# A change to a kernel

A Trainium2 kernel in raw Bass. Each change is traced through the code before it is run; then its result is given, and at the end why.

## The inputs

From the reference program:

~~~python
kernel_name = 'mk_conv_attn_hybrid_d2_conv_nchw256_r4_20bed1'
~~~

The reference program's inputs, by name, type and shape:

~~~text
x: float32 [8, 64, 16, 16]
L0_conv_w_reduce: float32 [16, 64]
L0_conv_b_reduce: float32 [16]
L0_conv_w_span: float32 [144, 16]
L0_conv_b_span: float32 [144]
L1_attn_att_w: float32 [192]
L1_attn_z_w: float32 [64, 128]
L1_attn_z_b: float32 [64]
L1_attn_r_w: float32 [64, 128]
L1_attn_r_b: float32 [64]
L1_attn_f_w: float32 [64, 128]
L1_attn_f_b: float32 [64]
L1_ffn_router_w: float32 [8, 64]
L1_ffn_w1: float32 [8, 682, 64]
L1_ffn_w2: float32 [8, 64, 682]
L1_ffn_w3: float32 [8, 682, 64]
~~~

## The kernel

This version passes the check below. Parts that the changes do not touch are left out, as marked.

~~~python
from contextlib import ExitStack
import numpy as np
import concourse.bass as bass
from concourse import mybir
F32 = mybir.dt.float32
BF16 = mybir.dt.bfloat16
I32 = mybir.dt.int32
U32 = mybir.dt.uint32
ALU = mybir.AluOpType
ACT = mybir.ActivationFunctionType
AX_X = mybir.AxisListType.X
P = 128
B, C, IMG = 8, 64, 16
PX = IMG * IMG
BLOCKS = B // 2
TOK = 2 * PX
TILES = TOK // P
HID = C // 4
TAPS, PADW = 9, IMG + 2
EXPERTS, HMOE, TOPK = 8, 682, 2
CHUNKS = -(-HMOE // P)
UPW, DNW = CHUNKS * P, CHUNKS * C
WIDE = UPW + DNW
TOKENS = BLOCKS * TOK
REGION = TOKENS // P
LISTED = TOKENS * TOPK // P + EXPERTS - 1
LONG = (LISTED - EXPERTS) // 2
SHORT = LISTED - 2 * LONG
SLOTS = LONG + SHORT
SPARE_TILE = EXPERTS * REGION
XS_TILES = SPARE_TILE + SHORT + 1
XS_ROWS = XS_TILES * P
ROWS = 2 * P
ROW = C + 2
GATE, DEST = C, C + 1
PAIRS = TOKENS * TOPK
YS_ROWS = PAIRS + XS_ROWS
WRING, XRING, HRING, YRING = 8, 8, 6, 4
FIRST_WEIGHTS = 3
PAIRS_UP = CHUNKS // 2
FILLS = 4
TAP_PAIRS = dict(A=(0, 1), B=(3, 4), C=(6, 7), D=(2, 5), E=(8,))
KM_BANK = dict(A=0, B=1, C=2, D=0, E=1)
PROD_AT = dict(A=0, B=2, C=4, D=6, E=8)
WIDTHS = dict(pairavg=P, wred=P, bred=1, ident=P, atts=1, attb=1, gw_rf=P, gw_z=C, b_rf=1, b_z=1, foldh=C,
              fold=C, rw=EXPERTS, iota=EXPERTS, tri=C, ones=C, ebase=TILES * EXPERTS // 2,
              limits=EXPERTS * REGION, slots=SLOTS, pairs2=SLOTS, one16=2 * EXPERTS, hop=2 * EXPERTS, next_e=2 * EXPERTS)
AT_COL, PACKED = {}, 0
for _name, _width in WIDTHS.items():
    AT_COL[_name] = slice(PACKED, PACKED + _width)
    PACKED += _width
EARLY = AT_COL["atts"].start
WARM_FIRST, WARM_LAST, WARM_END = 7, 40, 32
FRONT_PE = """gna_0 early_6 hid_0 early_2 tx_0 kmAB_0 gna_1 kmCD_0 ttA_0 ttB_0 kmE_0 ttD_0 hid_1 ttC_0 ttE_0 kmAB_1 tx_1 hid_2
kmCD_1 ttB_1 kmE_1 ttC_1 ttA_1 ttD_1 hid_3 ttE_1 n1T_0 kmAB_2 tx_2 S0_0 S1_0 ttB_2 kmCD_2 n1T_1 kmE_2 ttA_2
ttD_2 ttC_2 PT1_0 ttE_2 kmAB_3 PT0_0 S1_1 S0_1 U0_0 kmCD_3 U1_0 PT1_1 tx_3 kmE_3 RF_0 ttB_3 Z_0 PT0_1 n1T_2
ttA_3 ttC_3 ttD_3 ttE_3 fo_0 S0_2 U0_1 S1_2 U1_1 RF_1 n2T_0 Z_1 PT0_2 lg_0 PT1_2 U0_2 U1_2 rkb_0 rka_0 fo_1 RF_2
n1T_3 Z_2 S0_3 S1_3 fo_2 late_2 n2T_1 lg_1 PT0_3 rkb_1 U0_3 rka_1 late_5 PT1_3 late_2 U1_3 RF_3 n2T_2 Z_3 lg_2
late_4 rkb_2 fo_3 rka_2 late_14 n2T_3 lg_3 late_4 rkb_3 rka_3""".split()
FRONT_DVE = """gnm_0 gnv_0 xn_0 gnm_1 tpA_0 gnv_1 tpB_0 tpD_0 xn_1 tpC_0 tpE_0 xn_2 xn_3 st1_0 tpA_1 tpB_1 mv1_0 ve1_0 tpC_1
tpD_1 n1_0 tpE_1 st1_1 mv1_1 ve1_1 tpA_2 tpB_2 n1_1 mx1_0 mx0_0 tpD_2 tpC_2 nm1_0 tpE_2 nm0_0 tpA_3 tpB_3 st1_2
mx1_1 mx0_1 mv1_2 ve1_2 nm1_1 tpD_3 nm0_1 n1_2 tpE_3 tpC_3 mix_0 t2_0 st2_0 mx0_2 mv2_0 ve2_0 st1_3 mx1_2 n2_0
nm0_2 mv1_3 nm1_2 ve1_3 mix_1 top_0 oh_0 gsh_0 n1_3 gt_0 t2_1 pos_0 st2_1 mv2_1 ve2_1 mix_2 mx0_3 n2_1 t2_2
mx1_3 st2_2 nm0_3 top_1 gsh_1 oh_1 mv2_2 gt_1 pos_1 ve2_2 nm1_3 n2_2 top_2 mix_3 gsh_2 oh_2 gt_2 pos_2 t2_3
st2_3 mv2_3 ve2_3 n2_3 top_3 oh_3 gsh_3 gt_3 pos_3""".split()
FRONT_ACT = """hidr_0 hidr_1 ttok_0 hidr_2 hidr_3 ttok_1 q_0 k_0 ex1_0 ex0_0 q_1 k_1 pe1_0 ttok_2 pe0_0 ex1_1 ex0_1 ue_0 pe1_1
trf_0 tz_0 pe0_1 q_2 k_2 ttok_3 ex0_2 ue_1 ex1_2 trf_1 n2e_0 tz_1 pe0_2 pe1_2 gex_0 ue_2 trf_2 q_3 k_3 tz_2
ex0_3 n2e_1 ex1_3 pe0_3 gex_1 pe1_3 ue_3 trf_3 n2e_2 tz_3 gex_2 n2e_3 gex_3""".split()
FRONT_POOL = """gnp_0 gnp_1 pow1_0 pow1_1 pow1_2 pow2_0 pow1_3 sc0_0 pow2_1 sc1_0 sc2_0 sc3_0 sc0_1 pow2_2 sc1_1 sc2_1 sc3_1
sc0_2 pow2_3 sc1_2 sc2_2 sc3_2 sc0_3 sc1_3 sc2_3 sc3_3""".split()
BANK = dict(gna=7, hid=7, lg=7, rkb=7, tx=3, n1T=4, U0=4, fo=4, n2T=4, S0=5, PT0=5, RF=5, S1=6, PT1=6, Z=6)
READ_BY = dict(gna="gn_avg", hid="hidr", lg="top", rkb="pos", tx="ttok", n1T="k", U0="ue", fo="t2", n2T="n2e", S0="ex0",
               PT0="pe0", RF="trf", S1="ex1", PT1="pe1", Z="tz")
def stage_of(token):
    name, n = token.rsplit("_", 1)
    return name, int(n)
def build(nc, x, packed, wspan, wall, fill, out):
    with ExitStack() as ctx:
        def sb(name, shape, dt=F32, at=ctx):
            return at.enter_context(nc.sbuf_tensor(name, shape, dt))
        bank = [ctx.enter_context(nc.psum_tensor(f"bank{i}", [P, 512], F32)) for i in range(8)]
        par = sb("par", [P, PACKED])
        cols = {name: par[:, at] for name, at in AT_COL.items()}
        ident = cols["ident"]
        tri, ones, ebase = (cols[k].bitcast(BF16) for k in ("tri", "ones", "ebase"))
        span_sb = sb("span_sb", [P, TAPS * P])
        wbuf = sb("wbuf", [P, WRING, WIDE])
# ... lines 88 to 105 left out
        ln_ve = sb("ln_ve", [P, 2, BLOCKS, TILES])
        ln_rs = sb("ln_rs", [P, 2, BLOCKS, TILES])
        n1 = sb("n1", [P, BLOCKS, TILES, 2, C])
        nmx = sb("nmx", [P, BLOCKS, 2, 2])
        ssum = sb("ssum", [P, BLOCKS, 2, 2])
        rsum = sb("rsum", [P, BLOCKS, 2, 2])
        t2 = sb("t2", [P, BLOCKS, TILES, C])
        xrow = sb("xrow", [P, BLOCKS, TILES, TOPK, ROW])
        rmax = sb("rmax", [P, BLOCKS, TILES, EXPERTS])
        ridx = sb("ridx", [P, BLOCKS, TILES, EXPERTS], U32)
        oh = sb("oh", [P, BLOCKS, TILES, TOPK, EXPERTS], BF16)
        both = sb("both", [P, BLOCKS, TILES, EXPERTS], BF16)
        rex = sb("rex", [P, BLOCKS, TILES, EXPERTS])
        rz = sb("rz", [P, BLOCKS, 4, TILES])
        pick = sb("pick", [P, BLOCKS, TILES * TOPK, EXPERTS])
        pos = sb("pos", [P, BLOCKS, TILES * TOPK], U32)
        over = sb("over", [1, EXPERTS, REGION])
        tiles_of = sb("tiles_of", [1, EXPERTS])
        pairs_of = sb("pairs_of", [1, EXPERTS])
        entries = sb("entries", [1, 2, EXPERTS])
        moved = sb("moved", [1, 2 * EXPERTS + 1])
        upto = sb("upto", [1, 2 * EXPERTS])
        hops = sb("hops", [1, 2, 2 * EXPERTS])
        first2 = sb("first2", [1, SLOTS])
        first = sb("first", [1, SLOTS])
        passed = sb("passed", [1, SLOTS, 2 * EXPERTS])
        passed_x = sb("passed_x", [1, 2, SLOTS, 2 * EXPERTS])
        s_sum = sb("s_sum", [1, 2, SLOTS])
        table = sb("table", [1, 2, SLOTS], I32)
        front = ExitStack()
        prod = sb("prod", [P, BLOCKS, TAPS, PX], at=front)
        qT = sb("qT", [P, BLOCKS, TOK], at=front)
        kT = sb("kT", [P, BLOCKS, TOK], at=front)
        prob = sb("prob", [P, BLOCKS, 2, 2, PX], at=front)
        probT = sb("probT", [P, BLOCKS, 2, 2, PX], at=front)
        rf = sb("rf", [P, BLOCKS, TOK], at=front)
        mixed = sb("mixed", [P, BLOCKS, TOK], at=front)
        n2T = sb("n2T", [C, BLOCKS, TOK], at=front)
        front.close()
        xsl = sb("xsl", [P, XRING, 2, ROW])
        xT = sb("xT", [P, 2, ROWS])
        hbuf = sb("hbuf", [P, HRING, 2 * ROWS])
        ysb = sb("ysb", [P, 2, ROWS])
        yrow = sb("yrow", [P, YRING, 2, C])
        yfin = sb("yfin", [P, BLOCKS, 2, TOPK, 2, C])
        y_out = sb("y_out", [P, BLOCKS, PX])
        xs = nc.dram_tensor("xs", (XS_ROWS, ROW), F32).ap()
        ys = nc.dram_tensor("ys", (YS_ROWS, C), F32).ap()
        stages = """gn_stats gn_means gn_sums gn_avg gn_d gn_d2 gn_var gn_rstd gn_bias xn hid hidr kmAB kmCD kmE
        tpA tpB tpC tpD tpE tT ttok st1 mv1 ve1 pow1 n1 n1T q k S0 S1 mx0 mx1 ex0 ex1 rs0 rs1 nm0 nm1 PT0 PT1
        pe0 pe1 U0 U1 ue RF Z trf tz mix fo t2 st2 mv2 ve2 pow2 n2 n2T n2e lg max top oh0 both rka pick pos gsh gex
        rz0 rz1 rz2 rz3 gt""".split()
        others = """early_in late_in span_in fill_in pads_zero half_set ones_set dest_set half_b scattered totals over busy_set table_in tiles_of pairs_of entries moved
        moved_zero upto hops first2 first passed passed_x s_sum table T_ready xT_ready up_ready silu_ready h_ready down_done ysb_ready
        tok_ready gated ys_in fin_ready out_ready stored""".split()
        S = {n: ctx.enter_context(nc.semaphore(n)) for n in stages + others}
        x_in = [ctx.enter_context(nc.semaphore(f"x_in{p}")) for p in range(BLOCKS)]
        w_in = [ctx.enter_context(nc.semaphore(f"w_in{i}")) for i in range(WRING)]
        xsl_in = [ctx.enter_context(nc.semaphore(f"xsl_in{i}")) for i in range(XRING)]
        ys_out = [ctx.enter_context(nc.semaphore(f"ys_out{i}")) for i in range(YRING)]
        fin_in = [ctx.enter_context(nc.semaphore(f"fin_in{p}")) for p in range(BLOCKS)]
        block = ctx.enter_context(nc.Block())
        def parts(s):
            return 2 if s < LONG else 1
        def ys_landed(s):
            return 16 * sum(parts(u) for u in range(s % YRING, s + 1, YRING))
        def column(i):
            return slice((i % 2 * 2 + i // 2) * P, (i % 2 * 2 + i // 2 + 1) * P)
        def window(n, k, two=None):
            at = xpad[:, n, k // 3:k // 3 + IMG, k % 3:k % 3 + IMG]
            if two is None:
                return at
            step = (two // 3 - k // 3) * PADW + two % 3 - k % 3
            return bass.AP(at.tensor, at.offset, [list(at.ap[0]), [step, 2], [PADW, IMG], [1, IMG]])
        @block.sync
        def _(sp):
            def load_x(p):
                sp.dma_start(xin[:, p, :], x[2 * p:2 * p + 2].rearrange("b c s -> (b c) s")).then_inc(x_in[p], 16)
            load_x(0)
            sp.dma_start(par[:, 0:EARLY], packed[:, 0:EARLY]).then_inc(S["early_in"], 16)
            for p in range(1, BLOCKS):
                load_x(p)
            sp.dma_start(span_sb[:], wspan).then_inc(S["span_in"], 16)
            sp.dma_start(par[:, EARLY:PACKED], packed[:, EARLY:PACKED]).then_inc(S["late_in"], 16)
            part = XS_ROWS // FILLS
            for i in range(FILLS):
                sp.dma_start(xs[i * part:(i + 1) * part, :], fill[i * part:(i + 1) * part, :]).then_inc(S["fill_in"], 16)
            def load_weights(s):
                e = sp.value_load(table[0:1, 1, s:s + 1], min_val=0, max_val=EXPERTS - 1)
                sp.dma_start(wbuf[:, s % WRING, :], wall[bass.ds(e, 1)].rearrange("e p c -> (e p) c")).then_inc(w_in[s % WRING], 16)
            def load_rows(s):
                if s >= XRING:
                    sp.wait_ge(ys_out[(s - XRING) % YRING], ys_landed(s - XRING))
                row = sp.value_load(table[0:1, 0, s:s + 1], min_val=0, max_val=(XS_TILES - 2) * P)
                if s == 0:
                    sp.wait_ge(S["scattered"], 16 * BLOCKS * TILES * TOPK)
                held = parts(s)
                sp.dma_start(xsl[:, s % XRING, 0:held].rearrange("p a c -> p (a c)"),
                             xs[bass.ds(row, held * P)].rearrange("(p a) c -> p (a c)", a=held)).then_inc(xsl_in[s % XRING], 16)
            sp.wait_ge(S["table"], 2)
            for s in range(FIRST_WEIGHTS):
                load_weights(s)
            load_rows(0)
            for s in range(1, SLOTS):
                load_rows(s)
                if FIRST_WEIGHTS + s - 1 < WRING:
                    load_weights(FIRST_WEIGHTS + s - 1)
                if WRING <= s:
                    sp.wait_ge(S["down_done"], CHUNKS // 2 * (s - WRING + 1))
                    load_weights(s)
            for i in range(YRING):
                sp.wait_ge(ys_out[i], ys_landed(max(range(i, SLOTS, YRING))))
            rows = ys[0:PAIRS].rearrange("(p n j) c -> n p (j c)", p=P, n=BLOCKS)
            for n in range(BLOCKS):
                sp.dma_start(yfin[:, n].rearrange("p h k b c -> p (h k b c)"), rows[n]).then_inc(fin_in[n], 16)
            for n in range(BLOCKS):
                sp.wait_ge(S["out_ready"], n + 1)
                sp.dma_start(out[2 * n:2 * n + 2].rearrange("b c s -> (b c) s"), y_out[:, n, :]).then_inc(S["stored"], 16)
            sp.wait_ge(S["stored"], 16 * BLOCKS)
        @block.gpsimd
        def _(pool):
            g = nc.gpsimd
            g.memset(xpad[:].rearrange("p a y x -> p (a y x)"), 0.0).then_inc(S["pads_zero"], 1)
            g.memset(minus_half[:], -0.5).then_inc(S["half_set"], 1)
            g.memset(moved[:], 0.0).then_inc(S["moved_zero"], 1)
            g.iota(xrow[:, :, :, :, DEST].rearrange("p n (h b) k -> p (n h) b k", b=2).bitcast(I32),
                   [[2 * TOPK, BLOCKS * 2], [1, 2], [2, TOPK]], base=0, channel_multiplier=BLOCKS * TILES * TOPK).then_inc(S["dest_set"], 1)
            pool.wait_ge(S["pads_zero"], 1)
            pool.wait_ge(S["half_set"], 1)
            pool.wait_ge(S["moved_zero"], 1)
            pool.wait_ge(S["dest_set"], 1)
            g.memset(kT[C:P].rearrange("p n s -> p (n s)"), 1.0).then_inc(S["ones_set"], 1)
            pool.wait_ge(S["ones_set"], 1)
            def front(name, n):
                if name == "gnp":
                    blocks = (slice(0, 1), slice(1, BLOCKS))[n]
                    pool.wait_ge(S["gn_var"], n + 1)
                    g.tensor_tensor(gn_rstd[:, blocks], gn_var[:, blocks], minus_half[:, 0:blocks.stop - blocks.start],
# ... lines 244 to 248 left out
                elif name[:2] == "sc":
                    t = int(name[2])
                    pool.wait_ge(S["n2"], n + 1)
                    pool.wait_ge(S["pos"], n + 1)
                    pool.wait_ge(S["gt"], n + 1)
                    if n == 0:
                        pool.wait_ge(S["fill_in"], 16 * FILLS)
                    for k in range(TOPK):
                        j = t * TOPK + k
                        g.indirect_dma_start(xs, bass.IndirectOffsetOnAxis(ap=pos[:, n, j:j + 1], axis=0),
                                             xrow[:, n, t, k, :], None).then_inc(S["scattered"], 16)
                else:
                    raise KeyError(name)
            for token in FRONT_POOL:
                front(*stage_of(token))
            for s in range(SLOTS):
                pool.wait_ge(S["gated"], s + 1)
                for a in range(parts(s)):
                    dest = xsl[:, s % XRING, a, DEST:DEST + 1].bitcast(U32)
                    g.indirect_dma_start(ys, bass.IndirectOffsetOnAxis(ap=dest, axis=0),
                                         yrow[:, s % YRING, a, :], None).then_inc(ys_out[s % YRING], 16)
        @block.scalar
        def _(act):
# ... lines 272 to 275 left out
            def front(name, n):
                if name == "hidr":
                    act.wait_ge(S["hid"], n + 1)
                    a.activation(hid[:, n, :], bank[7][:, 0:PX], ACT.Relu, bias=cols["bred"]).then_inc(S["hidr"], 1)
                elif name == "ttok":
                    act.wait_ge(S["tT"], n + 1)
                    a.copy(t_tok[:, n].rearrange("p t c -> p (t c)"), bank[3][:, 0:PX]).then_inc(S["ttok"], 1)
                elif name == "q":
                    if n == 0:
                        act.wait_ge(S["late_in"], 16)
                        a.mul(half_b[:], cols["b_rf"], 0.5).then_inc(S["half_b"], 1)
                    act.wait_ge(S["n1T"], n + 1)
                    a.activation(qT[:, n, :], bank[4][:], ACT.Identity, bias=cols["attb"], scale=cols["atts"]).then_inc(S["q"], 1)
                elif name == "k":
                    act.wait_ge(S["n1T"], n + 1)
# ... lines 291 to 309 left out
                elif name == "tz":
                    act.wait_ge(S["Z"], n + 1)
                    a.activation(kT[C:P, n, :], bank[6][C:P, :], ACT.Tanh, bias=cols["b_z"][C:P]).then_inc(S["tz"], 1)
                elif name == "n2e":
                    act.wait_ge(S["n2T"], n + 1)
                    a.copy(n2T[:, n, :], bank[4][0:C, :]).then_inc(S["n2e"], 1)
                elif name == "gex":
                    act.wait_ge(S["gsh"], n + 1)
                    a.activation(rex[:, n], rex[:, n], ACT.Exp).then_inc(S["gex"], 1)
                else:
                    raise KeyError(name)
            for token in FRONT_ACT:
                front(*stage_of(token))
            a.activation(spare_act[:], half_b[:], ACT.Silu)
            def take_x(s):
                act.wait_ge(S["T_ready"], s + 1)
                for h in range(2):
                    last = a.copy(xT[h * C:(h + 1) * C, s % 2, 0:parts(s) * P], bank[0][0:C, 0:parts(s) * P])
                last.then_inc(S["xT_ready"], 1)
            def take_y(s):
                act.wait_ge(S["down_done"], (s + 1) * PAIRS_UP)
                a.copy(ysb[:, s % 2, 0:parts(s) * P], bank[6][:, 0:parts(s) * P]).then_inc(S["ysb_ready"], 1)
            take_x(0)
            for s in range(SLOTS):
                for i in range(PAIRS_UP):
                    q = s * PAIRS_UP + i
                    act.wait_ge(S["up_ready"], q + 1)
                    if q >= HRING:
                        act.wait_ge(S["down_done"], q - HRING + 1)
                    wide2 = 2 * parts(s) * P
                    a.activation(hbuf[:, q % HRING, 0:wide2], bank[i][:, 0:wide2], ACT.Silu).then_inc(S["silu_ready"], 1)
                if s + 1 < SLOTS:
                    take_x(s + 1)
                if s:
                    take_y(s - 1)
            take_y(SLOTS - 1)
            for n in range(BLOCKS):
                act.wait_ge(S["fin_ready"], n + 1)
                a.copy(y_out[:, n, :], bank[n][:, 0:PX]).then_inc(S["out_ready"], 1)
        @block.vector
        def _(dve):
            v = nc.vector
            def wide(ap, count):
                return ap.rearrange("p (t e) -> p t e", e=1).to_broadcast([P, TILES, count])
            def front(name, n):
# ... lines 355 to 362 left out
                elif name == "gnv":
                    blocks = (slice(0, 1), slice(1, BLOCKS))[n]
                    dve.wait_ge(S["gn_sums"], n + 1)
                    v.tensor_copy(gn_avg[:, blocks].rearrange("p a b -> p (a b)"),
# ... lines 367 to 374 left out
                elif name == "xn":
                    if n < 2:
                        blocks = (slice(0, 1), slice(1, BLOCKS))[n]
                        dve.wait_ge(S["gn_rstd"], n + 1)
                        v.scalar_tensor_tensor(gn_bias[:, blocks], gn_avg[:, blocks, 0], -1.0, gn_rstd[:, blocks],
# ... lines 380 to 385 left out
                elif name[:2] == "tp":
                    pair = TAP_PAIRS[name[2]]
                    dve.wait_ge(S["kmAB" if name[2] in "AB" else "kmCD" if name[2] in "CD" else "kmE"], n + 1)
                    if n == 0 and name == "tpA":
                        dve.wait_ge(S["xn"], 1)
                    at, kmap = PROD_AT[name[2]], bank[KM_BANK[name[2]]]
                    if len(pair) == 2:
                        v.tensor_tensor(prod[:, n, at:at + 2, :].rearrange("p k (y x) -> p k y x", y=IMG),
                                        kmap[:].rearrange("p (k y x) -> p k y x", k=2, y=IMG), window(n, *pair),
                                        ALU.mult).then_inc(S[name], 1)
                    else:
                        v.tensor_tensor(prod[:, n, at, :].rearrange("p (y x) -> p y x", y=IMG),
                                        kmap[:, 0:PX].rearrange("p (y x) -> p y x", y=IMG), window(n, *pair),
# ... lines 399 to 421 left out
                elif name in ("mx0", "mx1"):
                    r = int(name[2])
                    dve.wait_ge(S[f"S{r}"], n + 1)
                    v.tensor_reduce(nmx[:, n, r], bank[5 + r][:].rearrange("p (i j) -> p i j", i=2), AX_X, ALU.max,
                                    negate=True).then_inc(S[name], 1)
                elif name in ("nm0", "nm1"):
                    r = int(name[2])
# ... lines 429 to 462 left out
                elif name == "oh":
                    dve.wait_ge(S["top"], n + 1)
                    kinds = cols["iota"].rearrange("p (t k e) -> p t k e", t=1, k=1).to_broadcast([P, TILES, TOPK, EXPERTS])
                    found = ridx[:, n, :, 0:TOPK].rearrange("p t (k e) -> p t k e", e=1).to_broadcast([P, TILES, TOPK, EXPERTS])
                    v.tensor_tensor(oh[:, n], kinds, found, ALU.is_equal).then_inc(S["oh0"], 1)
                    dve.wait_ge(S["oh0"], n + 1)
                    v.tensor_tensor(both[:, n], oh[:, n, :, 0, :], oh[:, n, :, 1, :], ALU.add).then_inc(S["both"], 1)
                elif name == "pos":
                    dve.wait_ge(S["rka"], n + 1)
                    count = bank[7][:, 0:TILES * EXPERTS].rearrange("p (t k e) -> p t k e", k=1, e=EXPERTS).to_broadcast([P, TILES, TOPK, EXPERTS])
                    v.tensor_tensor(pick[:, n].rearrange("p (t k) e -> p t k e", k=TOPK), count, oh[:, n], ALU.mult).then_inc(S["pick"], 1)
                    dve.wait_ge(S["pick"], n + 1)
                    with nc.allow_low_precision(reason="whole numbers, one of them not zero"):
                        v.tensor_reduce(pos[:, n], pick[:, n], AX_X, ALU.add).then_inc(S["pos"], 1)
                elif name == "gt":
                    dve.wait_ge(S["gex"], n + 1)
# ... lines 479 to 486 left out
                    v.tensor_tensor(xrow[:, n, :, :, GATE], rex[:, n, :, 0:TOPK], wide(rz[:, n, 3], TOPK), ALU.mult).then_inc(S["gt"], 1)
                else:
                    raise KeyError(name)
            v.memset(busy[:], 1.0).then_inc(S["busy_set"], 1)
# ... lines 491 to 494 left out
            have = bank[4][0:1, 0:EXPERTS].rearrange("p (e j) -> p e j", j=1).to_broadcast([1, EXPERTS, REGION])
            v.tensor_tensor(over[:], have, cols["limits"][0:1].rearrange("p (e j) -> p e j", e=EXPERTS), ALU.is_gt).then_inc(S["over"], 1)
            dve.wait_ge(S["over"], 1)
            v.tensor_reduce(pairs_of[:], over[:].rearrange("p e (j two) -> p e j two", two=2)[:, :, :, 1], AX_X, ALU.add).then_inc(S["pairs_of"], 1)
# ... lines 499 to 505 left out
            every = entries[:].rearrange("p h e -> p (h e)")
            v.tensor_tensor_scan(upto[:], cols["one16"][0:1], every, 0.0, ALU.mult, ALU.add).then_inc(S["upto"], 1)
            v.scalar_tensor_tensor(hops[:, 0], every, -float(P), cols["hop"][0:1], ALU.mult, ALU.add).then_inc(S["hops"], 1)
            dve.wait_ge(S["moved"], 1)
            v.tensor_tensor(hops[:, 1], moved[:, 1:2 * EXPERTS + 1], moved[:, 0:2 * EXPERTS], ALU.subtract).then_inc(S["hops"], 1)
            dve.wait_ge(S["upto"], 1)
            v.tensor_scalar_min(first2[:], cols["pairs2"][0:1], upto[:, EXPERTS - 1:EXPERTS]).then_inc(S["first2"], 1)
            dve.wait_ge(S["hops"], 2)
            v.tensor_tensor(hops[:, 0], hops[:, 0], hops[:, 1], ALU.add).then_inc(S["hops"], 1)
            dve.wait_ge(S["first2"], 1)
            v.scalar_tensor_tensor(first[:], first2[:], 0.5, cols["slots"][0:1], ALU.mult, ALU.add).then_inc(S["first"], 1)
            dve.wait_ge(S["first"], 1)
            def by_stretch(ap):
                return ap.rearrange("p (s m) -> p s m", s=1).to_broadcast([1, SLOTS, 2 * EXPERTS])
            v.tensor_tensor(passed[:], by_stretch(upto[:]), first[:].rearrange("p (s m) -> p s m", m=1).to_broadcast([1, SLOTS, 2 * EXPERTS]),
                            ALU.is_le).then_inc(S["passed"], 1)
            dve.wait_ge(S["passed"], 1)
            v.tensor_tensor(passed_x[:, 1], passed[:], by_stretch(cols["next_e"][0:1]), ALU.mult).then_inc(S["passed_x"], 1)
            dve.wait_ge(S["hops"], 3)
            v.tensor_tensor(passed_x[:, 0], passed[:], by_stretch(hops[:, 0]), ALU.mult).then_inc(S["passed_x"], 1)
# ... lines 526 to 533 left out
            def gate(s):
                dve.wait_ge(S["tok_ready"], s + 1)
                dve.wait_ge(xsl_in[s % XRING], 16 * (s // XRING + 1))
                if s >= YRING:
                    dve.wait_ge(ys_out[s % YRING], ys_landed(s - YRING))
                held = parts(s)
                v.tensor_tensor(yrow[:, s % YRING, 0:held], bank[7][:, 0:held * C].rearrange("p (a c) -> p a c", a=held),
                                xsl[:, s % XRING, 0:held, GATE:GATE + 1].to_broadcast([P, held, C]), ALU.mult).then_inc(S["gated"], 1)
            for s in range(SLOTS):
                for i in range(PAIRS_UP):
                    q = s * PAIRS_UP + i
                    dve.wait_ge(S["silu_ready"], q + 1)
                    wide2 = 2 * parts(s) * P
                    v.tensor_tensor(hbuf[:, q % HRING, 0:wide2], hbuf[:, q % HRING, 0:wide2], bank[PAIRS_UP + i][:, 0:wide2], ALU.mult).then_inc(S["h_ready"], 1)
                if s >= 2:
                    gate(s - 2)
            gate(SLOTS - 2)
            gate(SLOTS - 1)
        @block.tensor
        def _(pe):
            t = nc.tensor
            before = {}
            def keep_busy(count, b):
                for _ in range(count):
                    t.matmul(bank[b][:], busy[:, 0:P], busy[:], start=True, stop=True)
            pe.wait_ge(S["busy_set"], 1)
            keep_busy(WARM_FIRST, 6)
            pe.wait_ge(S["early_in"], 16)
            def emptied(name):
                b = BANK[name]
                if b in before:
                    user, n = before[b]
                    pe.wait_ge(S[READ_BY[user]], n + 1)
            def front(name, n):
# ... lines 568 to 577 left out
                if name == "gna":
                    blocks = (slice(0, 1), slice(1, BLOCKS))[n]
                    pe.wait_ge(S["gn_means"], blocks.stop)
                    t.matmul(bank[7][:, 0:2 * (blocks.stop - blocks.start)], cols["pairavg"],
                             gn_mv[:, blocks].rearrange("p a b -> p (a b)"), start=True, stop=True).then_inc(S["gn_sums"], 1)
                elif name == "hid":
                    pe.wait_ge(S["xn"], n + 1)
                    t.matmul(bank[7][:, 0:PX], cols["wred"], window(n, 4), start=True, stop=True).then_inc(S["hid"], 1)
                elif name in ("kmAB", "kmCD", "kmE"):
                    pe.wait_ge(S["hidr"], n + 1)
                    if name == "kmAB":
                        if n:
                            pe.wait_ge(S["tpD"], n)
                            pe.wait_ge(S["tpE"], n)
                        else:
                            pe.wait_ge(S["span_in"], 16)
                        first, second = "A", "B"
                    elif name == "kmCD":
# ... lines 596 to 598 left out
                        first, second = "C", "D"
                    else:
                        pe.wait_ge(S["tpB"], n + 1)
                        first, second = "E", None
                    for i in range(len(TAP_PAIRS[first])):
                        half = slice(i * PX, (i + 1) * PX)
                        k = TAP_PAIRS[first][i]
                        last = t.matmul(bank[KM_BANK[first]][:, half], span_sb[0:2 * HID + 1, k * P:(k + 1) * P],
                                        hid[0:2 * HID + 1, n, :], start=True, stop=True)
                        if second:
                            k = TAP_PAIRS[second][i]
                            last = t.matmul(bank[KM_BANK[second]][:, half], span_sb[C:C + 2 * HID + 1, k * P:(k + 1) * P],
                                            hid[C:C + 2 * HID + 1, n, :], start=True, stop=True)
                    last.then_inc(S[name], 1)
                elif name == "tx":
                    pe.wait_ge(x_in[n], 16)
                    for i in range(2):
                        t.matmul(bank[3][:, i * P:(i + 1) * P], xin[:, n, i * P:(i + 1) * P], ident, start=i == 0, stop=False,
                                 is_transpose=True)
                    tt_left[n] = len(TAP_PAIRS)
                elif name[:2] == "tt":
# ... lines 620 to 622 left out
                    for k in range(at, at + len(TAP_PAIRS[name[2]])):
                        for i in range(2):
                            end = not tt_left[n] and k == at + len(TAP_PAIRS[name[2]]) - 1
                            last = t.matmul(bank[3][:, i * P:(i + 1) * P], prod[:, n, k, i * P:(i + 1) * P], ident,
                                            start=False, stop=end and i == 1, is_transpose=True)
                    if not tt_left[n]:
                        last.then_inc(S["tT"], 1)
                elif name == "n1T":
                    pe.wait_ge(S["n1"], n + 1)
                    for i in range(TILES):
                        last = t.transpose(bank[4][:, column(i)], n1[:, n, i].rearrange("p a c -> p (a c)"), ident)
                    last.then_inc(S["n1T"], 1)
                elif name in ("S0", "S1"):
# ... lines 636 to 639 left out
                    for i in range(2):
                        at = r * PX + i * P
                        last = t.matmul(bank[5 + r][:, i * PX:(i + 1) * PX], qT[:, n, at:at + P], kT[:, n, r * PX:(r + 1) * PX],
                                        start=True, stop=True)
                    last.then_inc(S[name], 1)
                elif name in ("PT0", "PT1"):
                    r = int(name[2])
                    pe.wait_ge(S[f"nm{r}"], n + 1)
                    for j in range(2):
                        for i in range(2):
                            o = j * PX + i * P
                            last = t.transpose(bank[5 + r][:, o:o + P], prob[:, n, r, i, j * P:(j + 1) * P], ident)
                    last.then_inc(S[name], 1)
                elif name in ("U0", "U1"):
# ... lines 654 to 659 left out
                elif name == "RF":
                    pe.wait_ge(S["ue"], n + 1)
                    t.matmul(bank[5][:], cols["gw_rf"], kT[:, n, :], start=True, stop=True).then_inc(S["RF"], 1)
                elif name == "Z":
                    pe.wait_ge(S["ue"], n + 1)
                    t.matmul(bank[6][C:P, :], cols["gw_z"], kT[:, n, :], start=True, stop=True).then_inc(S["Z"], 1)
                elif name == "fo":
                    pe.wait_ge(S["mix"], n + 1)
                    for i in range(TILES):
                        last = t.matmul(bank[4][:, i * C:(i + 1) * C], mixed[:, n, column(i)], cols["foldh"], start=True, stop=True)
                    last.then_inc(S["fo"], 1)
                elif name == "n2T":
                    pe.wait_ge(S["n2"], n + 1)
                    for i in range(TILES):
                        last = t.transpose(bank[4][0:C, i * P:(i + 1) * P], xrow[:, n, i, 0, 0:C], ident)
                    last.then_inc(S["n2T"], 1)
                elif name == "lg":
                    pe.wait_ge(S["n2e"], n + 1)
                    for i in range(TILES):
                        last = t.matmul(bank[7][:, i * EXPERTS:(i + 1) * EXPERTS], n2T[:, n, i * P:(i + 1) * P], cols["rw"][0:C],
                                        start=True, stop=True)
                    last.then_inc(S["lg"], 1)
                elif name == "rkb":
                    every = slice(0, TILES * EXPERTS)
                    t.matmul(bank[7][:, every], ones, ebase, start=True, stop=False)
                    for m in range(n):
                        for i in range(TILES):
                            pe.wait_ge(S["both"], m + 1)
                            t.matmul(bank[7][:, every].rearrange("p (t e) -> p t e", t=TILES), ones,
                                     both[:, m, i:i + 1, :].to_broadcast([P, TILES, EXPERTS]), start=False, stop=False)
                elif name == "rka":
                    pe.wait_ge(S["both"], n + 1)
                    counts = bank[7][:, 0:TILES * EXPERTS].rearrange("p (t e) -> p t e", t=TILES)
                    for i in range(TILES - 1):
                        t.matmul(counts[:, i + 1:TILES, :], ones, both[:, n, i:i + 1, :].to_broadcast([P, TILES - 1 - i, EXPERTS]),
                                 start=False, stop=False)
                    t.matmul(counts, tri, both[:, n], start=False, stop=True).then_inc(S["rka"], 1)
                else:
                    raise KeyError(name)
            tt_left = {}
            for token in FRONT_PE:
                front(*stage_of(token))
            pe.wait_ge(S["n2e"], BLOCKS)
            for m in range(BLOCKS):
                for i in range(TILES):
                    last = t.matmul(bank[4][:, 0:EXPERTS], ones, both[:, m, i, :], start=m + i == 0, stop=m == BLOCKS - 1 and i == TILES - 1)
            last.then_inc(S["totals"], 1)
            keep_busy(WARM_LAST, 2)
            def turn_x(s):
                pe.wait_ge(xsl_in[s % XRING], 16 * (s // XRING + 1))
                if s:
                    pe.wait_ge(S["silu_ready"], (s - 1) * PAIRS_UP + 1)
                for i in range(parts(s)):
                    last = t.transpose(bank[0][0:C, i * P:(i + 1) * P], xsl[:, s % XRING, i, 0:C], ident)
                last.then_inc(S["T_ready"], 1)
            def up(s, i):
                if i == 0:
                    pe.wait_ge(w_in[s % WRING], 16 * (s // WRING + 1))
                    pe.wait_ge(S["xT_ready"], s + 1)
                if s:
                    pe.wait_ge(S["h_ready"], (s - 1) * PAIRS_UP + i + 1)
                rows = parts(s) * P
                for h in range(2):
                    col = (2 * i + h) * P
                    half = slice(h * rows, (h + 1) * rows)
                    t.matmul(bank[i][:, half], wbuf[0:C, s % WRING, col:col + P], xT[0:C, s % 2, 0:rows], start=True, stop=True)
                    last = t.matmul(bank[PAIRS_UP + i][:, half], wbuf[C:P, s % WRING, col:col + P], xT[C:P, s % 2, 0:rows], start=True, stop=True)
                last.then_inc(S["up_ready"], 1)
            def down(s):
                if s:
                    pe.wait_ge(S["ysb_ready"], s)
                rows = parts(s) * P
                for i in range(PAIRS_UP):
                    q = s * PAIRS_UP + i
                    pe.wait_ge(S["h_ready"], q + 1)
                    for h in range(2):
                        col = UPW + (2 * i + h) * C
                        last = t.matmul(bank[6][h * C:(h + 1) * C, 0:rows], wbuf[:, s % WRING, col:col + C],
                                        hbuf[:, q % HRING, h * rows:(h + 1) * rows], start=i == 0, stop=i == PAIRS_UP - 1)
                    last.then_inc(S["down_done"], 1)
            def fold(s):
                pe.wait_ge(S["ysb_ready"], s + 1)
                if s:
                    pe.wait_ge(S["gated"], s)
                else:
                    pe.wait_ge(S["pos"], BLOCKS)
                for i in range(parts(s)):
                    last = t.matmul(bank[7][:, i * C:(i + 1) * C], ysb[:, s % 2, i * P:(i + 1) * P], cols["fold"], start=True, stop=True)
                last.then_inc(S["tok_ready"], 1)
            for name in ("tpC", "tpD", "tpE", "ttok", "n2e", "trf", "tz"):
                pe.wait_ge(S[name], BLOCKS)
            pe.wait_ge(S["over"], 1)
            turn_x(0)
            for s in range(SLOTS):
                for i in range(PAIRS_UP):
                    up(s, i)
                if s + 1 < SLOTS:
                    turn_x(s + 1)
                if s >= 2:
                    fold(s - 2)
                if s:
                    down(s - 1)
            fold(SLOTS - 2)
            down(SLOTS - 1)
            fold(SLOTS - 1)
            pe.wait_ge(S["h_ready"], SLOTS * CHUNKS // 2)
            for n in range(BLOCKS):
                for i in range(2):
                    t.matmul(bank[n][:, i * P:(i + 1) * P], t2[:, n, 2 * i:2 * i + 2].rearrange("p b c -> p (b c)"), ident,
                             start=i == 0, stop=False, is_transpose=True)
            keep_busy(WARM_END, 5)
            for n in range(BLOCKS):
                pe.wait_ge(fin_in[n], 16)
                for k in range(TOPK):
                    for i in range(2):
                        last = t.matmul(bank[n][:, i * P:(i + 1) * P], yfin[:, n, i, k].rearrange("p b c -> p (b c)"), ident,
                                        start=False, stop=k == TOPK - 1 and i == 1, is_transpose=True)
                last.then_inc(S["fin_ready"], 1)
def _bits(a):
    half = (np.ascontiguousarray(a, np.float32).view(np.uint32) >> 16).astype(np.uint16)
    return half.view(np.float32)
def _lay_out(i):
    f = np.float32
    x = np.ascontiguousarray(i["x"]).reshape(B, C, PX)
    packed = np.zeros((P, PACKED), f)
    def put(name):
        return packed[:, AT_COL[name]]
    for g in range(P // 2):
        put("pairavg")[2 * g:2 * g + 2, 2 * g:2 * g + 2] = 0.5
    for o in (0, C):
        for b in range(2):
            at = o + b * HID
            put("wred")[b * C:(b + 1) * C, at:at + HID] = i["L0_conv_w_reduce"].T
            put("bred")[at:at + HID, 0] = i["L0_conv_b_reduce"]
        put("bred")[o + 2 * HID, 0] = 1.0
    put("ident")[:] = np.eye(P, dtype=f)
    wa, wb, wc = (i["L1_attn_att_w"][k * C:(k + 1) * C] for k in range(3))
    put("atts")[0:C, 0], put("atts")[C:P, 0], put("attb")[0:C, 0] = wc, wa, wb
    for k, n in enumerate("rf"):
        put("gw_rf")[:, k * C:(k + 1) * C] = i[f"L1_attn_{n}_w"].T
        put("b_rf")[k * C:(k + 1) * C, 0] = i[f"L1_attn_{n}_b"]
    put("gw_z")[:] = i["L1_attn_z_w"].T
    put("b_z")[C:P, 0] = i["L1_attn_z_b"]
    for h in range(2):
        put("fold")[h * C:(h + 1) * C] = np.eye(C, dtype=f)
        put("foldh")[h * C:(h + 1) * C] = 0.5 * np.eye(C, dtype=f)
    put("rw")[0:C] = i["L1_ffn_router_w"].T
# ... lines 807 to 810 left out
    first[0] = np.tile(np.arange(EXPERTS, dtype=f) * TOKENS, TILES)
    put("ebase")[:] = _bits(first)
    put("limits")[0] = np.tile(np.arange(REGION, dtype=f) * P, EXPERTS)
    put("slots")[0] = np.arange(SLOTS, dtype=f)
    put("pairs2")[0] = 2 * np.minimum(np.arange(SLOTS, dtype=f), LONG)
    put("one16")[0] = 1.0
    put("hop")[0] = P * REGION
# ... lines 818 to 835 left out
    wall[:, :, UPW:] = w2.reshape(EXPERTS, CHUNKS, P, C).transpose(0, 2, 1, 3).reshape(EXPERTS, P, DNW)
    fill = np.zeros((XS_ROWS, ROW), f)
    fill[:, DEST] = (PAIRS + np.arange(XS_ROWS, dtype=np.int32)).view(f)
    return {"x": x, "packed": packed, "wspan": wspan.reshape(P, TAPS * P), "wall": wall, "fill": fill}
def kernel(**inputs):
    import concourse.bacc as _bacc
    from concourse.bass_utils import run_bass_kernel_spmd as _run
    arrays = _lay_out({k: np.asarray(a) for k, a in inputs.items()})
    nc = _bacc.Bacc("TRN2", target_bir_lowering=False, num_devices=1)
    args = [nc.dram_tensor(f"in_{k}", a.shape, F32, kind="ExternalInput").ap() for k, a in arrays.items()]
    out = nc.dram_tensor("out", (B, C, PX), F32, kind="ExternalOutput").ap()
    build(nc, *args, out)
    r = _run(nc, [{f"in_{k}": a for k, a in arrays.items()}], core_ids=[0])
    return r.results[0]["out"].reshape(B, C, IMG, IMG)
~~~

## The check

Each version is built for the chip and then run in the instruction-level simulator with its race detector on. The run must end, and the outputs must be finite and agree with the reference within bounds. A version can fail by a data race, a semaphore race, a deadlock, NaN or inf, wrong values, a read of memory that it has not written, or a refusal by the build. The simulator fills memory that was never written with NaN and refuses most reads of bytes that still belong to an earlier tile.

## Change 1, to the kernel above

~~~diff
--- before.py
+++ after.py
@@ -37,6 +37,7 @@
 YS_ROWS = PAIRS + XS_ROWS
 WRING, XRING, HRING, YRING = 8, 8, 6, 4
 FIRST_WEIGHTS = 3
+FOLD_AT = 2
 PAIRS_UP = CHUNKS // 2
 FILLS = 4
 TAP_PAIRS = dict(A=(0, 1), B=(3, 4), C=(6, 7), D=(2, 5), E=(8,))
@@ -142,7 +143,7 @@
         mixed = sb("mixed", [P, BLOCKS, TOK], at=front)
         n2T = sb("n2T", [C, BLOCKS, TOK], at=front)
         front.close()
-        xsl = sb("xsl", [P, XRING, 2, ROW])
+        xsl = sb("xsl", [P, XRING, 2, P])
         xT = sb("xT", [P, 2, ROWS])
         hbuf = sb("hbuf", [P, HRING, 2 * ROWS])
         ysb = sb("ysb", [P, 2, ROWS])
@@ -200,8 +201,8 @@
                 if s == 0:
                     sp.wait_ge(S["scattered"], 16 * BLOCKS * TILES * TOPK)
                 held = parts(s)
-                sp.dma_start(xsl[:, s % XRING, 0:held].rearrange("p a c -> p (a c)"),
-                             xs[bass.ds(row, held * P)].rearrange("(p a) c -> p (a c)", a=held)).then_inc(xsl_in[s % XRING], 16)
+                sp.dma_start(xsl[:, s % XRING, 0:held, 0:ROW],
+                             xs[bass.ds(row, held * P)].rearrange("(p a) c -> p a c", a=held)).then_inc(xsl_in[s % XRING], 16)
             sp.wait_ge(S["table"], 2)
             for s in range(FIRST_WEIGHTS):
                 load_weights(s)
@@ -710,7 +711,10 @@
                 if s:
                     pe.wait_ge(S["silu_ready"], (s - 1) * PAIRS_UP + 1)
                 for i in range(parts(s)):
-                    last = t.transpose(bank[0][0:C, i * P:(i + 1) * P], xsl[:, s % XRING, i, 0:C], ident)
+                    for h in range(2):
+                        half = slice(h * C, (h + 1) * C)
+                        last = t.matmul(bank[0][:, i * P + h * C:i * P + (h + 1) * C], xsl[half, s % XRING, i, :], ident[half, half],
+                                        start=True, stop=True, is_transpose=True)
                 last.then_inc(S["T_ready"], 1)
             def up(s, i):
                 if i == 0:
@@ -743,8 +747,11 @@
                     pe.wait_ge(S["gated"], s)
                 else:
                     pe.wait_ge(S["pos"], BLOCKS)
-                for i in range(parts(s)):
-                    last = t.matmul(bank[7][:, i * C:(i + 1) * C], ysb[:, s % 2, i * P:(i + 1) * P], cols["fold"], start=True, stop=True)
+                for h in range(2):
+                    for i in range(parts(s)):
+                        half = slice(h * C, (h + 1) * C)
+                        last = t.matmul(bank[7][:, i * C:(i + 1) * C], ysb[half, s % 2, i * P:(i + 1) * P], ident[half, half],
+                                        start=h + i == 0, stop=h == 1 and i == parts(s) - 1, is_transpose=True)
                 last.then_inc(S["tok_ready"], 1)
             for name in ("tpC", "tpD", "tpE", "ttok", "n2e", "trf", "tz"):
                 pe.wait_ge(S[name], BLOCKS)
@@ -752,11 +759,11 @@
             turn_x(0)
             for s in range(SLOTS):
                 for i in range(PAIRS_UP):
+                    if i == FOLD_AT and s >= 2:
+                        fold(s - 2)
                     up(s, i)
                 if s + 1 < SLOTS:
                     turn_x(s + 1)
-                if s >= 2:
-                    fold(s - 2)
                 if s:
                     down(s - 1)
             fold(SLOTS - 2)
~~~

### Trace

1. The diff, hunk by hunk.
   - `FOLD_AT = 2` is a new constant.
   - `xsl` becomes `[P, XRING, 2, P]`, so each row has 128 columns instead of 66.
   - The `load_rows` DMA writes `0:ROW` of each wide row and takes its source as `p a c`.
   - `turn_x` becomes two transposes per `i`, over partitions 0–63 and 64–127 of `xsl`, into `bank[0][:, ...]`.
   - `fold` replaces the product with `cols["fold"]` by transposes of the two partition halves of `ysb`, summed in bank 7.
   - `fold(s - 2)` moves from after `turn_x(s + 1)` to before `up(s, 2)`.

2. Space. With CHUNKS = 6 and PAIRS_UP = 3, `xsl` grows from 8·2·66·4 = 4224 to 8·2·128·4 = 8192 bytes. The back group is `xsl` 8192, `xT` 2048, `hbuf` 12288, `ysb` 2048, `yrow` 2048, `yfin` 8192 and `y_out` 4096, which makes 38912. The front group that it follows through `front.close()` starts with `prod`, 4·9·256·4 = 36864, followed by `qT`, 8192. The back group stays far inside the front group's extent, so the peak does not grow.

3. Does the shift bring a new overlap? If the closed stack's bytes are reused from their start, only `y_out` (34816 to 38912) reaches past `prod`, into `qT`. `y_out` is written by ACT after `fin_ready`, which PE raises at the very end, after its S0/S1 reads of `qT`. This closes.

4. The DMA. For `held` = 2 the destination is `[128, 2, 66]` and the source `xs[ds(row, 256)]` as `p a c` is `[128, 2, 66]`. For `held` = 1 both are `[128, 1, 66]`. Partitions stay in dim 0. GATE = 64 and DEST = 65 are still found by `gate` and by the indirect DMA. Slot reuse still waits on `ys_out`, which follows `gated`, `tok_ready` and therefore the earlier PE reads.

5. Who writes columns 66..127 of `xsl`, which `xsl[half, s % XRING, i, :]` now reads? No DMA does. Under the layout of step 3 those bytes lie in the first 8192 bytes of `prod`. The tpA–tpE products fill all nine taps of every block there. PE waits `tpC`, `tpD` and `tpE` for BLOCKS before `turn_x(0)`, and it read `prod` itself earlier. The values are therefore old but written and ordered.
   Do they matter? A transpose sends column c to output partition c, and `take_x` reads `bank[0][0:C]` only. Rows 64–127 of that result are not consumed before `up` overwrites bank 0. The address reuse itself is inferred from the code, so a small risk of an unwritten read remains.

6. Shapes in `turn_x`. The stationary operand is `[64, 128]`, the moving operand `ident[half, half]` is `[64, 64]`, and the output is `[128, 64]` at columns `i*128 + h*64`. For `h` = 1 both operands start at partition 64. Tokens land at columns 0–127 for `i` = 0 and 128–255 for `i` = 1, as before. Each `start=True` clears bits and not data, so the earlier columns survive.

7. Bank 0 against other engines, now on all partitions. `turn_x(s+1)` waits `silu_ready` for 3s+1, which is the silu of bank 0 for slot s. `up(s+1, 0)` waits `xT_ready`. For `turn_x(0)`, `tpD` covers the last DVE read of bank 0. This closes.

8. Values in `fold`. `ysb[0:64]` transposed plus `ysb[64:128]` transposed equals the former product with two stacked identities. `start` at `h + i == 0` clears bank 7. For (0,1) the bits are clear, so it overwrites. For (1,0) and (1,1) they are set, so it adds. The front's `tt` chain also sums fp32 transposes this way. `stop` comes on the last one. With `parts` = 1 the sequence is (0,0), then (1,0), which is also right.

9. Does the earlier `fold` deadlock? At s = 2, `fold(0)` needs `ysb_ready` 1. ACT runs `take_y(0)` in its iteration 1, after `down(0)`, which PE issued at the end of its own iteration 1. At a middle s, `fold(s-2)` needs `gated` s-2, from `gate(s-3)` in DVE iteration s-1, whose `tok_ready` came from PE iteration s-1. None of these needs `up(s, 2)`. The last two folds stay after the loop, so `tok_ready` keeps its order. `take_y(s-1)` overwrites `ysb` of s-3 only after `down(s-1)`, which PE issues after `fold(s-3)`. This closes.

10. Neighbours among the added PE instructions. In `turn_x`, (i=0, h=0) uses array rows 0–63 and (i=0, h=1) uses rows 64–127. Both write all 128 partitions of bank 0, back to back, with no wait between. In `fold` with two parts the order is (0,0), (0,1), (1,0), (1,1), so the step from (0,1) to (1,0) changes row half inside bank 7. With one part the two halves are adjacent and hit the same bytes.

11. Is PE order enough between them? The Trainium skill's TensorE page says that matmuls on different row groups run concurrently, with starts about 4 ns apart, while starts and ends stay in program order. Its PSUM page says that different row tiles cannot access one bank at the same time, that software must keep them apart, and that a collision gives an error or silently wrong sums. In-order completion does not stop the overlap, and there is no semaphore wait between the halves.

12. Is a different treatment visible in the printed code? `kmAB` sends rows starting at 0 to bank 0 and rows starting at 64 to bank 1. `up` sends rows 0–63 to `bank[i]` and rows 64–127 to `bank[PAIRS_UP + i]`. Each such pair has separate banks. The former `turn_x` and `fold` used all 128 rows, so no row tiles existed there. The lines of U0/U1 are left out.

13. Weighing. Values, shapes, slot reuse and the moved wait all hold. The stale columns of step 5 are ordered and unused. What remains is the pair of row tiles writing one bank, met first in `turn_x(0)` on bank 0 and again in `fold` on bank 7, with nothing separating the accesses. The forecast is a PSUM bank conflict. The doubt is whether the detector counts two PE writes issued in order as one; if it does, the version would pass.

Verdict before the run: it fails with a data race (chance of passing: 42 in 100).

### Result

The version failed with a data race.

~~~text
PsumBankConflict: PSUM bank conflict (core 0): PE WRITE(bank0) and the earlier PE WRITE(bank0) both use PSUM bank 0, partitions 0-31, and nothing orders them: the earlier instruction is PE instruction #405 and engine PE is only synchronized with PE instructions through #364. PSUM collision: two Tensor Engine matmuls from different row tiles (stationary operands at SBUF partitions 0 and 64, tiling mode 64x128) write the same PSUM bank quadrant (partitions 0-127 and 0-127) without ordering. The PE array runs different row tiles of one tiling mode concurrently; on trn2 this is NRT error 1004 (PSUM_COLLISION) at 4 or more fp32 columns per matmul and silently wrong sums at 1-2 columns.
Prior Instruction I-2889 :  PE Matmult wait:S[xsl_in0]>=16 out=[dt.float32@bank0_set:[[512, 128], [1, 64]]] in=[dt.float32@par_set+257:[[1093, 64], [1, 64]], dt.float32@xsl_set:[[2048, 64], [1, 128]]] start_tensor_calc=True stop_tensor_calc=True is_transpose=True tile_size=(64, 128) tile_position=(0, 0) 
Current Instruction I-2890 :  PE Matmult out=[dt.float32@bank0_set+64:[[512, 128], [1, 64]]] in=[dt.float32@par_set+70273:[[1093, 64], [1, 64]], dt.float32@xsl_set+131072:[[2048, 64], [1, 128]]] start_tensor_calc=True stop_tensor_calc=True is_transpose=True tile_size=(64, 128) tile_position=(64, 0) 
~~~

## Trying a fix

Steps 10, 11 and 13 found this fault: I-2889 at row tile 0 and I-2890 at row tile 64 write bank 0 in turn_x, with PE synchronized only through #364. Each half needs completion before the next, in fold's bank 7 too; one semaphore wait per half supplies it.

~~~diff
--- before.py
+++ after.py
@@ -159,5 +159,5 @@
         others = """early_in late_in span_in fill_in pads_zero half_set ones_set dest_set half_b scattered totals over busy_set table_in tiles_of pairs_of entries moved
         moved_zero upto hops first2 first passed passed_x s_sum table T_ready xT_ready up_ready silu_ready h_ready down_done ysb_ready
-        tok_ready gated ys_in fin_ready out_ready stored""".split()
+        tok_ready gated ys_in fin_ready out_ready stored x_half y_half""".split()
         S = {n: ctx.enter_context(nc.semaphore(n)) for n in stages + others}
         x_in = [ctx.enter_context(nc.semaphore(f"x_in{p}")) for p in range(BLOCKS)]
@@ -711,9 +711,12 @@
                 if s:
                     pe.wait_ge(S["silu_ready"], (s - 1) * PAIRS_UP + 1)
-                for i in range(parts(s)):
-                    for h in range(2):
+                for h in range(2):
+                    for i in range(parts(s)):
                         half = slice(h * C, (h + 1) * C)
                         last = t.matmul(bank[0][:, i * P + h * C:i * P + (h + 1) * C], xsl[half, s % XRING, i, :], ident[half, half],
                                         start=True, stop=True, is_transpose=True)
+                    if h == 0:
+                        last.then_inc(S["x_half"], 1)
+                        pe.wait_ge(S["x_half"], s + 1)
                 last.then_inc(S["T_ready"], 1)
             def up(s, i):
@@ -753,4 +756,7 @@
                         last = t.matmul(bank[7][:, i * C:(i + 1) * C], ysb[half, s % 2, i * P:(i + 1) * P], ident[half, half],
                                         start=h + i == 0, stop=h == 1 and i == parts(s) - 1, is_transpose=True)
+                    if h == 0:
+                        last.then_inc(S["y_half"], 1)
+                        pe.wait_ge(S["y_half"], s + 1)
                 last.then_inc(S["tok_ready"], 1)
             for name in ("tpC", "tpD", "tpE", "ttok", "n2e", "trf", "tz"):
~~~

Each slot now finishes its row-0 transposes before a row-64 transpose writes the same bank. Every wait names an increment already issued by PE, so no deadlock follows, and both counts rise once per slot. Two semaphores are added. The entries to the next use of each bank already pass through ACT or DVE. The remaining risk is the stale read of xsl columns 66 to 127, which the first fault may have hidden. Chance of passing: 80 in 100.

The patched version passed the check.

The pass confirms that a completion wait between the halves answers the conflict, and that reading `xsl` columns 66 to 127 is not refused. It is a cure, not run on a chip. It gives up the overlap of the two row halves in `turn_x` and `fold`. "one semaphore wait per half": it is one wait per call, between the halves.

## Why change 1 failed

The deciding rule stands in the message and in the Trainium skill's PSUM page: different row tiles must not access one bank at the same time, and software has to order them. Before the change, `turn_x` and `fold` used all 128 rows, so no row tiles existed there. The fault is also one on a chip: that page reports error 1004, measured at four or more fp32 columns per matmul. This kernel on a chip: not run.

The trace in hindsight. Step 11 decided it and holds: "In-order completion does not stop the overlap". Step 13 ranked bank 0 in `turn_x(0)` first, rightly. Its doubt is settled: two PE writes from different row tiles of one tiling mode into the same PSUM bank quadrant, issued in order with no wait between them, do count as a conflict.

The patched version keeps the wide `xsl`, the transposes summed in bank 7 and the `fold` before `up(s, 2)`, which supports steps 4, 6, 8 and 9 in the simulator. The sums of steps 2 and 3 recount: 38912 and 36864 bytes, with `y_out` from 34816.

The patched version still reads columns 66 to 127, so the unwritten read that step 5 left as a small risk did not show. The address reuse after `front.close()` remains inferred, as a pass does not print the layout. Step 12 left U0/U1 unjudged because lines are left out.

To carry over. When a matmul or transpose is split by contraction rows into different row tiles of one tiling mode, as here at partitions 0 and 64, check that the parts share no PSUM bank and 32-partition quadrant (separate banks are the simple way) or that a completion wait or an explicit drain stands between them; neither issue order nor disjoint columns is enough.
